# A change to a kernel

A Trainium2 kernel in raw Bass. Each change is traced through the code before it is run; then its result is given, and at the end why.

## The inputs

From the reference program:

~~~python
kernel_name = 'mk_decoder_postln_d1_seqx_r8_24f122'
~~~

The reference program's inputs, by name, type and shape:

~~~text
x: float32 [16, 128, 256]
ctx_512: float32 [16, 128, 64]
L0_attn_Wqkv_w: float32 [288, 256]
L0_attn_Wqkv_b: float32 [288]
L0_attn_out_w: float32 [256, 256]
L0_attn_out_b: float32 [256]
L0_ffn_gate_w: float32 [256, 8]
L0_ffn_base_gate_up: float32 [256, 1024]
L0_ffn_base_down: float32 [512, 256]
L0_ffn_expert_gate_up: float32 [8, 256, 1024]
L0_ffn_expert_down: float32 [8, 512, 256]
~~~

## The kernel

This version passes the check below. Parts that the changes do not touch are left out, as marked.

~~~python
from contextlib import ExitStack
import numpy as np
import concourse.bass as bass
from concourse import mybir
F32 = mybir.dt.float32
F32R = mybir.dt.float32r
BF16 = mybir.dt.bfloat16
ALU = mybir.AluOpType
ACT = mybir.ActivationFunctionType
AX = mybir.AxisListType
# ... lines 11 to 16 stand in the diff
EPS = 1e-5
# ... lines 18 to 24 stand in the diff
SLOTS = SORTED + SORTED % 2
NO_ROW = 8191
TO_128 = 1.5 * 2.0 ** 30
GROUP = 512
TILES = GROUP // P
GROUPS_FIRST = 2
RING = 3
# ... lines 32 to 35 left out
PIECES = HALF // PIECE
ROUTE_COLS = 2 * P + SLOTS + EXPERTS * EXPERTS + PICKS + 1 + EXPERTS
PE_ORDER = [
    ("s_proj", 0, 1), ("c_max", 2, 0), ("s_main", 0, 2), ("s_turn", 0, 3), ("c_max", 3, 0), ("s_res", 0, 1), ("s_main", 1, 2),
    ("c_shift", 0, 0), ("s_max", 0, 3), ("c_sum", 1, -1), ("c_main", 0, 0), ("c_out", 0, -1), ("c_main", 1, 0), ("s_sum", 0, 2),
    ("s_max", 1, 3), ("c_turn", 0, 1), ("c_main", 2, 0), ("s_qkv", 0, 4), ("s_shift", 0, 3), ("c_max", 0, 1), ("x2_logit", 0, -3),
# ... lines 42 to 65 stand in the diff
FIRST_STEP, LAST_STEP = -max(DELTAS), B - 1 - min(DELTAS)
UNROLL = 4
LOOP_FROM = 2 - min(DELTAS)
LOOP_STEPS = (B - max(DELTAS) - LOOP_FROM) // UNROLL * UNROLL
SCORE_USE = {"s_max": ("s_max_read", 2), "s_main": ("s_exp", 2), "c_max": ("c_max_read", 4), "c_main": ("c_exp", 4)}
PROB_USE = {"s_exp": ("s_summed", 1), "c_exp": ("c_summed", 2)}
SUM_USE = {"s_sum": ("s_sum_read", 1), "c_sum": ("c_sum_read", 1)}
MISC_USE = {
    "s_qkv": [("s_qkv_read", 1, 1)],
    "s_turn": [("s_q_read", 2, 1), ("s_q_read", 2, 2), ("s_k_read", 1, 1)],
# ... lines 76 to 82 stand in the diff
    "x2_turn": [("x2_read", 1, 1)],
    "x2_logit": [("x2_logit_read", 1, 1)],
}
class Seq:
    def __init__(self, off, i=None, stride=2):
        self.off, self.i, self.stride = off, i, stride
    def at(self, per, plus=0):
        v = per * self.off + plus
        return v if self.i is None else self.i * (self.stride * per) + v
    def back(self, n):
        return Seq(self.off - n, self.i, self.stride)
    @property
    def odd(self):
        return self.off % 2
    @property
    def exists(self):
        return 0 <= self.off < B if self.i is None else self.off >= 0
def wait(eng, sem, seq, per=1, upto=None):
    assert seq.i is None or seq.exists
    if seq.exists:
        eng.wait_ge(sem, seq.at(per, per if upto is None else upto))
# ... lines 104 to 110 stand in the diff
        n = self._at(stage, unit, part)
        return ((seq.off - self.uses[n][3]) * len(self.uses) + n) % self.slots
    def wait_free(self, eng, sems, stage, unit, seq, part=0):
        n = self._at(stage, unit, part)
        at = (seq.off - self.uses[n][3]) * len(self.uses) + n
        while True:
            at -= self.slots
            step, m = divmod(at, len(self.uses))
            _, _, _, delta, name, per, upto = self.uses[m]
            if step + delta < -2 * len(self.uses):
                return
            before = Seq(step + delta, seq.i, seq.stride)
            assert seq.i is None or before.exists
            if before.exists:
                eng.wait_ge(sems[name], before.at(per, upto))
                return
def rings():
    score, prob, summed, misc = [], [], [], []
    for stage, unit, delta in ACT_ORDER:
# ... lines 130 to 132 left out
    for stage, unit, delta in PE_ORDER:
        if stage in SCORE_USE:
            name, per = SCORE_USE[stage]
            score.append((stage, unit, 0, delta, name, per, unit + 1))
        if stage in SUM_USE and unit == 0:
            name, per = SUM_USE[stage]
# ... lines 139 to 145 stand in the diff
    split = nc.dram_tensor("split_w", (EXPERTS, 4 * PIECES, P, PIECE), F32, kind="Internal").ap()
    with ExitStack() as both:
        def sb(name, shape, dt=F32, scope=both):
            return scope.enter_context(nc.sbuf_tensor(name, shape, dt))
        stream = sb("stream", [P, B, D])
# ... lines 151 to 157 left out
        base_loaded = both.enter_context(nc.semaphore("base_loaded"))
        base_split = both.enter_context(nc.semaphore("base_split"))
        x2_stored = both.enter_context(nc.semaphore("x2_stored"))
        split_stored = [both.enter_context(nc.semaphore(f"split_stored{p}")) for p in range(2)]
# ... lines 162 to 166 left out
def attention(nc, x, xT, ctx, ctxT, wqkvT, bqkv, woT, bo, consts, stream, ident, eps, base_gu, base_down,
              gate_w, gate, base_hi, base_lo, base_dn, base_loaded, base_split, expert_w, split, split_stored, xT2, x2, x2_stored,
              logits):
    score_ring, prob_ring, sum_ring, misc_ring = rings()
    with ExitStack() as scope:
        def sb(name, shape, dt=F32):
            return scope.enter_context(nc.sbuf_tensor(name, shape, dt))
# ... lines 174 to 180 stand in the diff
        mask_qk, mask_kq = sb("mask_qk", [P, 4, P], BF16), sb("mask_kq", [P, 4, P], BF16)
        blk_s, blk_c = cst[:, 3 * P:3 * P + 2], cst[:, 3 * P + 2:3 * P + 6]
        neg_s, neg_c = cst[0:32, 3 * P + 6:3 * P + 14], cst[0:32, 3 * P + 14:3 * P + 22]
        raw_wqkv, raw_wo = sb("raw_wqkv", [P, 2, QKV]), sb("raw_wo", [P, 2, D])
# ... lines 185 to 194 stand in the diff
        k_s = two("k_s", [P, 2, S], F32R)
        v_s = two("v_s", [P, 32])
        max_s = sb("max_s", [P, 32])
        sumT_s = sb("sumT_s", [P, 512])
# ... lines 199 to 205 stand in the diff
        k_c = two("k_c", [P, 2, 4, S], F32R)
        v_c = two("v_c", [P, 2 * 144])
        max_c = sb("max_c", [P, 32])
        sumT_c = sb("sumT_c", [P, 512])
        rden_c = sb("rden_c", [P, 32])
        ctx_c = sb("ctx_c", [P, D])
# ... lines 212 to 231 stand in the diff
        def f32(ap):
            return ap.bitcast(F32)
        def value_places(v):
            return v[:].rearrange("p (a c) -> p a c", a=2)[:, :, 0:128].rearrange("p a (j s) -> p a j s", j=4)
        def run(eng, order, stages):
            def step(s, i=None):
                for stage, unit, delta in order:
                    seq = Seq(s + delta, i, UNROLL)
                    if seq.exists:
                        stages[stage](seq, unit)
            for s in range(FIRST_STEP, LAST_STEP + 1):
                step(s)
        def wait_loaded(eng, sems, seq, loads=1):
            v = 16 * loads * (seq.off // 2 + 1)
            eng.wait_ge(sems[seq.odd], v if seq.i is None else seq.i * (8 * loads * seq.stride) + v)
        block = scope.enter_context(nc.Block())
        @block.sync
        def _(sp):
            sp.dma_start(raw_wqkv[:], wqkvT.rearrange("(k p) n -> p k n", p=P)).then_inc(sem["weights_loaded"], 16)
            sp.dma_start(cst[:], consts[:, 0:CONST_COLS]).then_inc(sem["consts_loaded"], 16)
            sp.dma_start(b_qkv[:], bqkv.partition_broadcast(P)).then_inc(sem["weights_loaded"], 16)
            def load_wo():
                sp.dma_start(raw_wo[:], woT.rearrange("(k p) n -> p k n", p=P)).then_inc(wo_loaded, 16)
                sp.dma_start(b_o[:], bo.partition_broadcast(P)).then_inc(wo_loaded, 16)
            def load_xT(seq, unit):
                tokens = bass.ds(seq.at(S), S)
                wait(sp, sem["xT_split"], seq.back(2))
                sp.dma_start(xT_in[seq.odd][:], xT.rearrange("(k p) t -> p k t", p=P)[:, :, tokens])\
# ... lines 260 to 269 stand in the diff
                wait(sp, sem["ctx_v_set"], seq.back(2))
                sp.dma_start(ctxT_in[seq.odd][:], ctxT[:, :, tokens]).then_inc(ctx_loaded[seq.odd], 16)
                sp.dma_start(ctx_in[seq.odd][:], ctx[tokens, :]).then_inc(ctx_loaded[seq.odd], 16)
            def load_base(seq, unit):
                if seq.off == 0:
                    sp.dma_start(raw_base[:], base_gu.rearrange("(k p) n -> p k n", p=P)).then_inc(base_loaded, 16)
                    sp.dma_start(base_dn[:], base_down.rearrange("(k p) n -> p k n", p=P)).then_inc(base_loaded, 16)
                    sp.dma_start(gate[:], gate_w.rearrange("(k p) n -> p k n", p=P)).then_inc(base_loaded, 16)
            def load_w(seq, unit):
                wait(sp, sem["w_low"], seq.back(2), 3)
                sp.dma_start(raw_w[seq.odd][:], expert_w[seq.off]).then_inc(w_loaded[seq.odd], 16)
            def store_w(seq, unit):
                wait(sp, sem["w_low"], seq, 3)
                for part in range(2):
                    at = PIECES * (2 * part + seq.odd)
                    sp.dma_start(split[seq.off // 2, at:at + PIECES].rearrange("c p n -> p c n"),
                                 f32(halves[seq.odd][:, part, :]).rearrange("p (c n) -> p c n", n=PIECE)).then_inc(split_stored[seq.odd], 16)
# ... lines 287 to 293 stand in the diff
        @block.gpsimd
        def _(pool):
            for p in range(2):
                pool.memset(v_s[p][:], 0.0)
                zero = pool.memset(v_c[p][:], 0.0)
            zero.then_inc(sem["values_set"], 1)
            pool.wait_ge(sem["values_set"], 1)
            for p in range(2):
                pool.memset(v_s[p][:, HD:HD + 1], 1.0)
# ... lines 303 to 314 stand in the diff
                    pool.wait_ge(base_loaded, 48)
                if k in (0, 1):
# ... lines 317 to 329 stand in the diff
                wait(pool, sem["c_main_full"], seq.back(2), 4)
                for a in range(2):
                    ins = pool.tensor_tensor(
# ... lines 333 to 339 stand in the diff
                p = seq.odd
                wait_loaded(act, ctx_loaded, seq, 2)
                wait(act, sem["ctx_k_set"], seq.back(1))
                act.copy(k_split[:], ctxT_in[p][:]).then_inc(sem["ctx_k_hi"], 1)
            def c_values(seq, unit):
                p = seq.odd
                wait_loaded(act, ctx_loaded, seq, 2)
                wait(act, sem["c_summed"], seq.back(2), 2)
# ... lines 348 to 359 stand in the diff
                wait(act, sem["s_qkv_read"], seq)
                wait(act, sem["s_k_full"], seq.back(1))
                wait(act, sem["s_summed"], seq.back(2))
                q = qkv[:, 0:D].rearrange("p (n c) -> p n c", c=32)
                act.copy(rows_s[:, 0:8, 0:32], q)
                act.copy(rows_s[:, 0:8, 64:96], q)
                act.copy(rows_s[:, 8, 0:64].rearrange("p (r d) -> p r d", d=HD), qkv[:, D:D + HD].unsqueeze(1).broadcast_to([P, 4, HD]))
                act.copy(v_s[p][:, 0:HD], qkv[:, D + HD:QKV]).then_inc(sem["s_rows_hi"], 1)
            def s_turn(seq, unit):
                wait(act, sem["s_main_full"], seq.back(2), 2)
                for u in range(2):
                    n = misc_ring.slot("s_turn", 0, seq, u)
# ... lines 372 to 377 stand in the diff
                prob_ring.wait_free(act, sem, stage, unit, seq)
                act.activation(prob[:, m, :], scores[:, n, :], ACT.Exp, scale=scale).then_inc(sem[exped], 1)
            def s_exp(seq, unit):
                exp_unit("s_exp", "s_main", unit, seq, 2, SCALE_S, "s_main_full", "s_exp")
            def c_exp(seq, unit):
                exp_unit("c_exp", "c_main", unit, seq, 4, SCALE_X, "c_main_full", "c_exp")
            def s_read(seq, unit):
                n = sum_ring.slot("s_sum", 0, seq)
                wait(act, sem["s_summed"], seq)
                wait(act, sem["s_out_full"], seq.back(1))
                act.copy(sumT_s[:], sums[:, n, :]).then_inc(sem["s_sum_read"], 1)
            def c_read(seq, a):
                n = sum_ring.slot("c_sum", 0, seq)
                wait(act, sem["c_summed"], seq, 2)
                wait(act, sem["c_out_full"], seq.back(1))
                act.copy(sumT_c[:], sums[:, n, :]).then_inc(sem["c_sum_read"], 1)
            def s_proj(seq, unit):
                n = misc_ring.slot("s_proj", 0, seq)
                wait(act, sem["s_ctx_full"], seq)
                wait(act, sem["s_res_full"], seq.back(1))
                act.copy(ctxT_hi[:], misc[:, n, 0:2 * S].rearrange("p (k t) -> p k t", k=2)).then_inc(sem["s_ctx_hi"], 1)
# ... lines 399 to 410 left out
            def c_log(seq, unit):
# ... lines 412 to 414 left out
            def c_rows(seq, unit):
                wait(act, sem["x1_set"], seq)
                wait(act, sem["c_q_full"], seq.back(1), 2)
                for part in (0, 2):
                    for a in range(2):
                        ins = act.copy(
# ... lines 421 to 423 left out
            def c_turn(seq, unit):
# ... lines 425 to 430 left out
            def w_high(seq, unit):
                p, n = seq.odd, HALF // 2
                wait_loaded(act, w_loaded, seq)
                if unit == 0 and seq.off >= 2:
                    wait_loaded(act, split_stored, seq.back(2), 2)
                act.copy(halves[p][:, 0, n * unit:n * unit + n], raw_w[p][:, n * unit:n * unit + n]).then_inc(sem["w_high"], 1)
            def x2_logit(seq, unit):
                n = misc_ring.slot("x2_logit", 0, seq)
                wait(act, sem["x2_logit"], seq)
                act.copy(logits[:, seq.off, :], misc[:, n, 0:EXPERTS]).then_inc(sem["x2_logit_read"], 1)
            def x2_read(seq, unit):
                n = misc_ring.slot("x2_turn", 0, seq)
                wait(act, sem["x2_turned"], seq)
                act.copy(xT2[:, :, S * seq.off:S * seq.off + S], misc[:, n, 0:2 * S].rearrange("p (k t) -> p k t", k=2))\
                    .then_inc(sem["x2_read"], 1)
            act.preload_act_table_set("natural_log_exp_and_others")
            act.wait_ge(sem["weights_loaded"], 32)
# ... lines 448 to 454 stand in the diff
        def _(dve):
            dve.memset(max_s[:], 0.0)
            dve.memset(eps[:], EPS).then_inc(sem["tables"], 1)
            dve.wait_ge(sem["consts_loaded"], 16)
            dve.tensor_copy(ident_r[:], cst[:, 0:P]).then_inc(sem["tables"], 1)
            dve.wait_ge(sem["w_hi"], 1)
            dve.tensor_tensor(wqkv_lo[:], raw_wqkv[:], f32(wqkv_hi[:]), ALU.subtract).then_inc(sem["w_split"], 1)
# ... lines 462 to 465 left out
            for p in range(2):
                dve.tensor_copy(k_s[p][96:128], blk_s[96:128].unsqueeze(2).broadcast_to([32, 2, S]))
                for a in range(2):
                    ins = dve.tensor_copy(k_c[p][96:128, a], blk_c[96:128].unsqueeze(2).broadcast_to([32, 4, S]))
            ins.then_inc(sem["tables"], 1)
            def s_bias(seq, unit):
                n = misc_ring.slot("s_qkv", 0, seq)
                wait(dve, sem["s_qkv_full"], seq)
                wait(dve, sem["s_rows_lo"], seq.back(1))
                dve.tensor_tensor(qkv[:], misc[:, n, 0:QKV], b_qkv[:], ALU.add).then_inc(sem["s_qkv_read"], 1)
            def s_rows(seq, unit):
                wait(dve, sem["s_rows_hi"], seq)
                dve.tensor_tensor(rows_s[:, 0:8, 32:64], qkv[:, 0:D].rearrange("p (n c) -> p n c", c=32),
                                  f32(rows_s[:, 0:8, 0:32]), ALU.subtract)
                dve.tensor_tensor(rows_s[:, 8, 64:96].rearrange("p (r d) -> p r d", d=HD),
# ... lines 481 to 492 stand in the diff
                if unit == 0:
                    wait(dve, sem[shifted], seq.back(1))
                dve.tensor_reduce(out_[:, 8 * unit:8 * unit + 8], scores[:, n, :].rearrange("p (h k) -> p h k", k=S),
                                  AX.X, ALU.max).then_inc(sem[read], 1)
            def s_max(seq, unit):
                row_max("s_max", unit, seq, 2, "s_max_full", "s_max_read", max_s, "s_shift_full")
            def c_max(seq, unit):
                row_max("c_max", unit, seq, 4, "c_max_full", "c_max_read", max_c, "c_shift_full")
            def shift_rows(stage, seq, q, neg, full, read):
                n = misc_ring.slot(stage, 0, seq)
                wait(dve, sem[full], seq)
                dve.tensor_tensor(q[seq.odd][96:128], misc[0:32, n, 0:S].unsqueeze(1).broadcast_to([32, 8, S]),
                                  neg.unsqueeze(2).broadcast_to([32, 8, S]), ALU.mult).then_inc(sem[read], 1)
            def s_shift(seq, unit):
                shift_rows("s_shift", seq, q_s, neg_s, "s_shift_full", "s_shift_read")
            def c_shift(seq, unit):
                shift_rows("c_shift", seq, q_c, neg_c, "c_shift_full", "c_shift_read")
            def s_den(seq, unit):
                n = misc_ring.slot("s_out", 0, seq)
                wait(dve, sem["s_out_full"], seq)
                wait(dve, sem["s_ctx"], seq.back(1))
                dve.reciprocal(rden_s[:], misc[:, n, :].rearrange("p (m s) -> p m s", s=32)[:, :, HD:HD + 1].squeeze(2))\
                    .then_inc(sem["s_den_set"], 1)
            def s_out(seq, unit):
                n = misc_ring.slot("s_out", 0, seq)
                part = misc[:, n, :].rearrange("p (i h b s) -> p i h b s", i=4, h=2, b=2)
                wait(dve, sem["s_den_set"], seq)
                wait(dve, sem["s_ctx_full"], seq.back(2))
                for g in range(2):
                    ins = dve.tensor_tensor(ctx_s[seq.odd][:, P * g:P * g + P].rearrange("p (i b d) -> p i b d", i=4, b=2),
                                            part[:, :, g, :, 0:HD],
                                            rden_s[:].rearrange("p (i h b) -> p i h b", i=4, h=2)[:, :, g, :].unsqueeze(3)
                                            .broadcast_to([P, 4, 2, HD]), ALU.mult)
                ins.then_inc(sem["s_ctx"], 1)
            def s_proj(seq, unit):
                n = misc_ring.slot("s_proj", 0, seq)
# ... lines 529 to 555 stand in the diff
                dve.memset(norm[k]["t"][:, 0:1], 0.0)
                dve.bn_aggr(norm[k]["mv"][:], norm[k]["stats"][:]).then_inc(sem[f"{k}_mv"], 1)
            def newton(k, seq, unit):
                r, t, mv, done = norm[k]["r"], norm[k]["t"], norm[k]["mv"], sem[f"{k}_newton"]
                if unit == 0:
                    wait(dve, sem[f"{k}_rsqrt0"], seq)
# ... lines 562 to 582 stand in the diff
                dve.tensor_tensor(k_split[64:96], ctxT_in[p][64:96], f32(k_split[64:96]), ALU.subtract).then_inc(sem["ctx_k_lo"], 1)
            def c_rows(seq, unit):
                wait(dve, sem["c_rows_hi"], seq)
                for a in range(2):
                    ins = dve.tensor_tensor(
# ... lines 588 to 590 left out
                ins.then_inc(sem["c_rows_lo"], 1)
            def w_low(seq, third):
                p, n = seq.odd, HALF // 3
                if third == 0:
                    wait(dve, sem["w_high"], seq, 2)
                dve.tensor_tensor(halves[p][:, 1, n * third:n * third + n], raw_w[p][:, n * third:n * third + n],
                                  f32(halves[p][:, 0, n * third:n * third + n]), ALU.subtract).then_inc(sem["w_low"], 1)
            def c_den(seq, unit):
# ... lines 599 to 603 left out
            def c_out(seq, unit):
                n = misc_ring.slot("c_out", 0, seq)
                part = misc[:, n, :].rearrange("p (g j a s) -> p g j a s", g=4, j=4, a=2)
                wait(dve, sem["c_den_set"], seq)
                wait(dve, sem["c_res"], seq.back(1))
                for a in range(2):
                    ins = dve.tensor_tensor(
                        ctx_c[:, P * a:P * a + P].rearrange("p (j g d) -> p g j d", j=4, g=4), part[:, :, :, a, 0:XD],
                        rden_c[:].rearrange("p (g j a) -> p g j a", g=4, j=4)[:, :, :, a].unsqueeze(3).broadcast_to([P, 4, 4, XD]),
                        ALU.mult)
                ins.then_inc(sem["c_ctx"], 1)
            def c_res(seq, unit):
                wait(dve, sem["c_ctx"], seq)
# ... lines 617 to 631 stand in the diff
            def three(out_, a_hi, a_lo, w_hi, w_lo, first, last):
                pe.matmul(out_, a_hi, w_hi, start=first, stop=False)
# ... lines 634 to 640 stand in the diff
                    mm = three(misc[:, n, 0:QKV], xT_hi[p][:, k, :], xT_lo[p][:, k, :], wqkv_hi[:, k, :], wqkv_lo[:, k, :],
                               k == 0, k == 1)
                mm.then_inc(sem["s_qkv_full"], 1)
            def s_turn(seq, unit):
                wait(pe, sem["s_rows_lo"], seq)
                if seq.i is None and seq.off == 0:
                    pe.wait_ge(sem["tables"], 3)
                for u in range(2):
                    n = misc_ring.slot("s_turn", 0, seq, u)
                    misc_ring.wait_free(pe, sem, "s_turn", 0, seq, u)
                    for j in range(4):
                        mm = pe.transpose(misc[0:96, n, S * j:S * j + S].bitcast(F32R), rows_s[:, 4 * u + j, :], ident_r[:])
                    mm.then_inc(sem["s_q_full"], 1)
                n = misc_ring.slot("s_turn", 0, seq, 2)
                misc_ring.wait_free(pe, sem, "s_turn", 0, seq, 2)
                pe.transpose(misc[0:96, n, 0:S].bitcast(F32R), rows_s[:, 8, :], ident_r[:]).then_inc(sem["s_k_full"], 1)
            def s_max(seq, unit):
                p, n = seq.odd, score_ring.slot("s_max", unit, seq)
                wait(pe, sem["s_q_read"], seq, 2, unit + 1)
                wait(pe, sem["s_k_read"], seq)
                score_ring.wait_free(pe, sem, "s_max", unit, seq)
                for bank in range(2):
                    at = 512 * bank
# ... lines 664 to 673 left out
            def s_shift(seq, unit):
                shift("s_shift", seq, max_s, "s_max_read", 2, "s_shift_full")
            def c_shift(seq, unit):
                shift("c_shift", seq, max_c, "c_max_read", 4, "c_shift_full")
            def s_main(seq, b):
# ... lines 679 to 681 left out
                for bank in range(2):
                    at = 512 * bank
# ... lines 684 to 686 left out
                mm.then_inc(sem["s_main_full"], 1)
            def s_sum(seq, unit):
                p, n = seq.odd, sum_ring.slot("s_sum", 0, seq)
                wait(pe, sem["s_exp"], seq, 2)
                wait(pe, sem["s_rows_hi"], seq)
                sum_ring.wait_free(pe, sem, "s_sum", 0, seq)
                for h in range(2):
                    for b in range(2):
                        at = 64 * h + 32 * b
# ... lines 696 to 698 left out
            def turn_sums(stage, seq, unit, source, read, full):
                n = misc_ring.slot(stage, unit, seq)
                wait(pe, sem[read], seq)
                misc_ring.wait_free(pe, sem, stage, unit, seq)
# ... lines 703 to 705 left out
            def s_out(seq, b):
                turn_sums("s_out", seq, b, sumT_s, "s_sum_read", "s_out_full")
            def c_out(seq, a):
                turn_sums("c_out", seq, a, sumT_c, "c_sum_read", "c_out_full")
            def s_proj(seq, unit):
                n = misc_ring.slot("s_proj", 0, seq)
                wait(pe, sem["s_ctx"], seq)
                misc_ring.wait_free(pe, sem, "s_proj", 0, seq)
                for k in range(2):
# ... lines 715 to 729 stand in the diff
                    n = misc_ring.slot("c_turn", 0, seq, u)
                    misc_ring.wait_free(pe, sem, "c_turn", 0, seq, u)
                    for j in range(4):
                        mm = pe.transpose(misc[0:96, n, S * j:S * j + S].bitcast(F32R), rows_c[:, 4 * u + j, :], ident_r[:])
                    mm.then_inc(sem["c_q_full"], 1)
            def c_max(seq, unit):
# ... lines 736 to 738 left out
                score_ring.wait_free(pe, sem, "c_max", unit, seq)
# ... lines 740 to 753 left out
                wait(pe, sem["c_exp"], seq, 4, 2 * a + 2)
# ... lines 755 to 764 left out
                wait(pe, sem["x2_set"], seq)
# ... lines 766 to 771 left out
                wait(pe, sem["x2_read"], seq)
# ... lines 773 to 779 left out
            run(pe, PE_ORDER, dict(s_qkv=s_qkv, s_turn=s_turn, s_max=s_max, s_shift=s_shift, s_main=s_main, s_sum=s_sum, s_out=s_out,
                         s_proj=s_proj, s_res=s_res, c_turn=c_turn, c_max=c_max, c_shift=c_shift, c_main=c_main,
                         c_sum=c_sum, c_out=c_out, x2_turn=x2_turn, x2_logit=x2_logit))
def experts(nc, split, split_stored, routing, x2, x2_stored, shared, stream, xT2, eps, ident, logits, base_hi, base_lo, base_dn,
            base_loaded, base_split, out):
    with ExitStack() as scope:
        def sb(name, shape, dt=F32):
            return scope.enter_context(nc.sbuf_tensor(name, shape, dt))
        def two(name, shape, dt=F32):
            return [sb(f"{name}{p}", shape, dt) for p in range(2)]
        def three(name, shape, dt=F32):
            return [sb(f"{name}{p}", shape, dt) for p in range(3)]
# ... lines 792 to 800 left out
        cst = sb("route_cst", [P, ROUTE_COLS])
        earlier = cst[:, 0:P]
        lanes = cst[:, P:2 * P]
        starts = cst[:, 2 * P:2 * P + SLOTS]
        at = 2 * P + SLOTS
        before = cst[:, at:at + EXPERTS * EXPERTS].rearrange("p (n m) -> p n m", m=EXPERTS)
# ... lines 807 to 832 left out
        slot = {n: sb(f"found_{n}", [P, SLOTS]) for n in "lane id none".split()}
# ... lines 834 to 838 left out
        stats, mv = sb("stats", [P, B, 6]), sb("mv", [P, B, 2])
# ... lines 840 to 843 left out
        sem = {n: scope.enter_context(nc.semaphore("b_" + n)) for n in names}
# ... lines 845 to 851 left out
        uses = sum(base_uses[:GROUPS_FIRST], []) + [("sorted", j, 0) for j in range(SORTED)] + sum(base_uses[GROUPS_FIRST:], [])
        outs = [("base", t) for t in range(TILES * GROUPS_FIRST)] + [("sorted", j) for j in range(SORTED)] +\
            [("base", t) for t in range(TILES * GROUPS_FIRST, B)]
        FIRST_OUTS = TILES * GROUPS_FIRST
# ... lines 856 to 869 left out
        def f32(ap):
            return ap.bitcast(F32)
# ... lines 872 to 876 left out
        def _(sp):
# ... lines 878 to 888 left out
            for e in range(RING, EXPERTS):
                done = sp.value_load(free_after[0:1, e - RING:e - RING + 1], min_val=FIRST_OUTS, max_val=FIRST_OUTS + SORTED)
# ... lines 891 to 938 left out
        def _(act):
# ... lines 940 to 982 left out
            for n, (a, b) in enumerate(NORM_PARTS):
# ... lines 984 to 988 left out
                for t in range(a, HALVES[n]):
                    ins = act.activation(stream[:, t, :], stream[:, t, :], ACT.Identity, bias=shift[:, t:t + 1], scale=rstd[:, t:t + 1])
# ... lines 991 to 993 left out
        def _(dve):
            done = [0]
# ... lines 996 to 1107 left out
                        .then_inc(sem["summed"], 1)
                    dve.wait_ge(sem["summed"], CHOICES * t + c + 1)
# ... lines 1110 to 1115 left out
            def variance(n):
                a, b = NORM_PARTS[n]
                dve.wait_ge(sem["aggr"], b)
                for t in range(a, b):
                    ins = dve.bn_aggr(mv[:, t, :], stats[:, t, :])
# ... lines 1121 to 1130 left out
            def scale(n, a, b):
                for t in range(a, b):
                    ins = dve.tensor_scalar(stream[:, t, :], stream[:, t, :], mv[:, t, 0:1], rstd[:, t:t + 1], ALU.subtract, ALU.mult)
# ... lines 1134 to 1205 left out
        def _(pe):
# ... lines 1207 to 1232 left out
            def base_half(g, c, h):
                u, at = use_of("base", g, c), INNER * h + P * c
# ... lines 1235 to 1296 left out
            def outer(j):
                o = outs.index(("sorted", j))
                into = y_bank(o)
                def w(part, c):
                    at = 2 * INNER + D * (c % 2)
# ... lines 1302 to 1345 left out
def constants():
# ... lines 1347 to 1351 left out
    at = 3 * P
    for b in range(2):
        c[:, at + b] = np.where(r < 96, r % 32 // HD == b, (r < 96 + HEADS) & (r % 2 == b))
    for j in range(4):
        c[:, at + 2 + j] = np.where(r < 96, r % 32 // XD == j, r % 4 == j)
# ... lines 1357 to 1362 stand in the diff
    parts = [
        (p[:, None] < p[None, :]),
        np.tile(p, (P, 1)),
        np.tile(P * np.arange(SLOTS), (P, 1)),
# ... lines 1367 to 1395 left out
~~~

## The check

Each version is built for the chip and then run in the instruction-level simulator with its race detector on. The run must end, and the outputs must be finite and agree with the reference within bounds. A version can fail by a data race, a semaphore race, a deadlock, NaN or inf, wrong values, a read of memory that it has not written, or a refusal by the build. The simulator fills memory that was never written with NaN and refuses most reads of bytes that still belong to an earlier tile.

## Change 1, to the kernel above

~~~diff
--- before.py
+++ after.py
@@ -11,6 +11,7 @@
 B, S, D = 16, 128, 256
 HEADS, HD = 16, 16
 XKV, XG, XD = 8, 4, 8
+XT_BUFS = 4
 INNER, EXPERTS = 512, 8
 P = 128
 QKV = D + 2 * HD
@@ -18,7 +19,7 @@
 MASKED = -1e30
 SCALE_S = float(HD) ** -0.5
 SCALE_X = float(XD) ** -0.5
-CONST_COLS = 3 * P + 22
+CONST_COLS = 4 * P + 22
 CHOICES = 2
 PICKS = CHOICES * B
 SORTED = (CHOICES * B * S + EXPERTS * (P - 1)) // P
@@ -42,24 +43,23 @@
     ("c_sum", 0, 0), ("c_main", 3, 0), ("s_out", 0, 2), ("x2_turn", 0, -2), ("c_max", 1, 1),
 ]
 ACT_ORDER = [
-    ("s_proj", 0, 1), ("x2_read", 0, -3), ("c_values", 0, 0), ("s_turn", 0, 3), ("s_exp", 0, 2), ("c_log", 0, -2),
+    ("s_proj", 0, 1), ("x2_read", 0, -3), ("c_values", 0, 0), ("s_turn", 0, 3), ("s_keys", 0, 3), ("s_exp", 0, 2), ("c_log", 0, -2),
     ("c_rsqrt", 0, -2), ("s_split", 0, 4), ("s_exp", 1, 2), ("s_log", 0, 1), ("s_rsqrt", 0, 1), ("c_keys", 0, 2),
-    ("c_read", 0, -1), ("c_exp", 0, 0), ("c_rows", 0, 1), ("c_exp", 1, 0), ("c_turn", 0, 1), ("c_exp", 2, 0), ("w_high", 0, 2),
+    ("c_read", 0, -1), ("c_exp", 0, 0), ("s_ln", 0, 1), ("c_rows", 0, 1), ("c_exp", 1, 0), ("c_turn", 0, 1), ("c_exp", 2, 0), ("c_ln", 0, -2), ("w_high", 0, 2),
     ("s_read", 0, 2), ("x2_logit", 0, -3), ("w_high", 1, 2), ("s_rows", 0, 4), ("c_exp", 3, 0),
 ]
 DVE_ORDER = [
     ("w_low", 2, 0), ("s_den", 0, 1), ("s_out", 0, 1), ("c_max", 1, 0), ("s_rows", 0, 3), ("s_proj", 0, 1), ("c_max", 2, 0),
-    ("c_stats", 0, -2), ("c_keys", 0, 1), ("s_turn", 0, 3), ("c_aggr", 0, -2), ("c_max", 3, 0), ("s_res", 0, 1),
-    ("c_newton", 0, -2), ("s_stats", 0, 1), ("c_newton", 1, -2), ("s_aggr", 0, 1), ("c_shift", 0, 0), ("s_newton", 0, 1),
-    ("s_max", 0, 3), ("s_newton", 1, 1), ("c_newton", 2, -2), ("s_newton", 2, 1), ("s_ln", 0, 1), ("w_low", 0, 1),
-    ("c_den", 0, -1), ("c_ln", 0, -2), ("c_rows", 0, 1), ("c_out", 0, -1), ("s_max", 1, 3), ("c_res", 0, -1), ("w_low", 1, 1),
+    ("c_stats", 0, -2), ("c_keys", 0, 1), ("c_aggr", 0, -2), ("c_max", 3, 0),     ("c_newton", 0, -2), ("s_stats", 0, 1), ("c_newton", 1, -2), ("s_aggr", 0, 1), ("c_shift", 0, 0), ("s_newton", 0, 1),
+    ("s_max", 0, 3), ("s_newton", 1, 1), ("c_newton", 2, -2), ("s_newton", 2, 1), ("s_newton", 3, 1), ("w_low", 0, 1),
+    ("c_den", 0, -1), ("c_newton", 3, -2), ("c_rows", 0, 1), ("c_out", 0, -1), ("s_max", 1, 3), ("c_res", 0, -1), ("w_low", 1, 1),
     ("s_bias", 0, 4), ("s_shift", 0, 3), ("c_max", 0, 1),
 ]
 POOL_ORDER = [
-    ("base_split", 0, -3), ("c_keys", 0, -2), ("x_bias", 0, -1), ("s_split", 0, 1),
+    ("base_split", 0, -3), ("c_keys", 0, -2), ("s_split", 0, 1),
 ]
 SP_ORDER = [
-    ("load_xT", 0, 4), ("load_ctx", 0, 2), ("load_base", 0, 2), ("load_x", 0, 2), ("store_w", 0, 0), ("load_w", 0, 3),
+    ("load_xT", 0, 4), ("load_ctx", 0, 2), ("load_base", 0, 2), ("store_w", 0, 0), ("load_w", 0, 3),
     ("store_x2", 0, -2),
 ]
 DELTAS = [d for order in (PE_ORDER, ACT_ORDER, DVE_ORDER, POOL_ORDER, SP_ORDER) for _, _, d in order]
@@ -76,7 +76,6 @@
     "s_shift": [("s_shift_read", 1, 1)],
     "s_out": [("s_ctx", 1, 1)],
     "s_proj": [("s_ctx_read", 1, 1)],
-    "s_res": [("s_res_read", 1, 1)],
     "c_turn": [("c_q_read", 2, 1), ("c_q_read", 2, 2)],
     "c_shift": [("c_shift_read", 1, 1)],
     "c_out": [("c_ctx", 1, 1)],
@@ -104,7 +103,7 @@
 class Ring:
     def __init__(self, slots, uses):
         self.slots, self.uses = slots, uses
-        assert 2 * len(uses) % slots == 0
+        assert slots > 0
     def _at(self, stage, unit, part):
         return next(n for n, u in enumerate(self.uses) if u[:3] == (stage, unit, part))
     def slot(self, stage, unit, seq, part=0):
@@ -139,7 +138,7 @@
             summed.append((stage, unit, 0, delta, name, per, 1))
         for part, (name, per, upto) in enumerate(MISC_USE.get(stage, [])):
             misc.append((stage, unit, part, delta, name, per, unit + 1 if upto is None else upto))
-    return Ring(2, score), Ring(4, prob), Ring(2, summed), Ring(2, misc)
+    return Ring(2, score), Ring(4, prob), Ring(1, summed), Ring(2, misc)
 def decoder_layer(nc, x, xT, ctx, ctxT, wqkvT, bqkv, woT, bo, gate_w, base_gu, base_down, expert_w, consts, routing, out):
     x2 = nc.dram_tensor("x2", (B * S, D), F32, kind="Internal").ap()
     shared = nc.dram_tensor("chosen_y", (CHOICES * B * S, D), F32, kind="Internal").ap()
@@ -174,7 +173,8 @@
         def two(name, shape, dt=F32):
             return [sb(f"{name}{p}", shape, dt) for p in range(2)]
         scores = scope.enter_context(nc.psum_tensor("scores", [P, 2, 1024], F32))
-        sums = scope.enter_context(nc.psum_tensor("sums", [P, 2, 512], F32))
+        sums = scope.enter_context(nc.psum_tensor("sums", [P, 1, 512], F32))
+        pre1 = scope.enter_context(nc.psum_tensor("pre1", [P, 512], F32))
         misc = scope.enter_context(nc.psum_tensor("misc", [P, 2, 512], F32))
         cst = sb("cst", [P, CONST_COLS])
         ident_r, ident_b = sb("ident_r", [P, P], F32R), sb("ident_b", [P, P], BF16)
@@ -185,10 +185,10 @@
         wqkv_hi, wqkv_lo = sb("wqkv_hi", [P, 2, QKV], F32R), sb("wqkv_lo", [P, 2, QKV], F32R)
         wo_hi, wo_lo = sb("wo_hi", [P, 2, D], F32R), sb("wo_lo", [P, 2, D], F32R)
         b_qkv, b_o = sb("b_qkv", [P, QKV]), sb("b_o", [P, D])
-        xT_in, x_in = two("xT_in", [P, 2, S]), two("x_in", [P, D])
+        b_o_rows, two_rows = sb("b_o_rows", [P, D], F32R), sb("two_rows", [P, P], F32R)
+        xT_in = two("xT_in", [P, 2, S])
         ctxT_in, ctx_in = two("ctxT_in", [96, 2, S]), two("ctx_in", [P, XKV * XD])
-        xT_hi, xT_lo = two("xT_hi", [P, 2, S], F32R), two("xT_lo", [P, 2, S], F32R)
-        x_bias = two("x_bias", [P, D])
+        xT_hi, xT_lo = ([sb(f"{n}{p}", [P, 2, S], F32R) for p in range(XT_BUFS)] for n in ("xT_hi", "xT_lo"))
         qkv = sb("qkv", [P, QKV])
         rows_s = sb("rows_s", [P, 9, 96], F32R)
         q_s = two("q_s", [P, 8, S], F32R)
@@ -199,7 +199,7 @@
         rden_s = sb("rden_s", [P, 16])
         ctx_s = two("ctx_s", [P, D])
         ctxT_hi, ctxT_lo = sb("ctxT_hi", [P, 2, S], F32R), sb("ctxT_lo", [P, 2, S], F32R)
-        pre1, x1 = two("pre1_", [P, D]), [sb(f"x1_{p}", [P, D]) for p in range(UNROLL)]
+        x1 = [sb(f"x1_{p}", [P, D]) for p in range(UNROLL)]
         rows_c = sb("rows_c", [P, 8, 96], F32R)
         q_c = two("q_c", [P, 8, S], F32R)
         k_split = sb("k_split", [96, 2, S], F32R)
@@ -212,20 +212,19 @@
         pre2 = two("pre2_", [P, D])
         prob = sb("prob", [P, 4, 1024])
         norm = {k: dict(stats=sb(f"stats_{k}", [P, 6]), mv=sb(f"mv_{k}", [P, 2]), ln=sb(f"ln_{k}", [P, 1]),
-                        r=sb(f"r_{k}", [P, 1]), t=sb(f"t_{k}", [P, 3])) for k in "sc"}
+                        r=sb(f"r_{k}", [P, 1]), t=sb(f"t_{k}", [P, 4])) for k in "sc"}
         raw_base = sb("raw_base", [P, 2, 2 * INNER])
         raw_w, halves = two("raw_w", [P, HALF]), two("halves", [P, 2, HALF], F32R)
         names = """w_high w_low x2_turned x2_read x2_logit x2_logit_read base_high consts_loaded weights_loaded w_hi w_split wo_split tables values_set
-            xT_hi_set xT_split x_biased s_qkv_full s_qkv_read s_rows_hi s_rows_lo s_q_full s_q_read s_k_full s_k_read
+            xT_hi_set xT_split s_qkv_full s_qkv_read s_rows_hi s_rows_lo s_q_full s_q_read s_k_full s_k_read
             s_max_full s_max_read s_shift_full s_shift_read s_main_full s_exp s_summed s_sum_read
-            s_out_full s_den_set s_ctx s_ctx_full s_ctx_hi s_ctx_read s_res_full s_res_read s_stats s_mv s_ln s_rsqrt0
+            s_out_full s_den_set s_ctx s_ctx_full s_ctx_hi s_ctx_read s_res_full s_stats s_mv s_ln s_rsqrt0
             s_newton x1_set
             ctx_k_hi ctx_k_lo ctx_k_set ctx_v_set c_rows_hi c_rows_lo c_q_full c_q_read c_max_full c_max_read c_shift_full
             c_shift_read c_main_full c_exp c_summed c_sum_read c_out_full c_den_set c_ctx c_res
             c_stats c_mv c_ln c_rsqrt0 c_newton x2_set""".split()
         sem = {n: scope.enter_context(nc.semaphore(n)) for n in names}
         xT_loaded = [scope.enter_context(nc.semaphore(f"xT_loaded{p}")) for p in range(2)]
-        x_loaded = [scope.enter_context(nc.semaphore(f"x_loaded{p}")) for p in range(2)]
         ctx_loaded = [scope.enter_context(nc.semaphore(f"ctx_loaded{p}")) for p in range(2)]
         w_loaded = [scope.enter_context(nc.semaphore(f"w_loaded{p}")) for p in range(2)]
         wo_loaded = scope.enter_context(nc.semaphore("wo_loaded"))
@@ -260,10 +259,6 @@
                     .then_inc(xT_loaded[seq.odd], 16)
                 if seq.i is None and seq.off == 0:
                     load_wo()
-            def load_x(seq, unit):
-                tokens = bass.ds(seq.at(S), S)
-                wait(sp, sem["x_biased"], seq.back(2))
-                sp.dma_start(x_in[seq.odd][:], x[tokens, :]).then_inc(x_loaded[seq.odd], 16)
             def load_ctx(seq, unit):
                 tokens = bass.ds(seq.at(S), S)
                 wait(sp, sem["ctx_k_lo"], seq.back(2))
@@ -287,7 +282,7 @@
             def store_x2(seq, unit):
                 wait(sp, sem["x2_set"], seq)
                 sp.dma_start(x2[S * seq.off:S * seq.off + S, :], stream[:, seq.off, :]).then_inc(x2_stored, 16)
-            run(sp, SP_ORDER, dict(load_xT=load_xT, load_x=load_x, load_ctx=load_ctx, load_base=load_base, load_w=load_w, store_w=store_w,
+            run(sp, SP_ORDER, dict(load_xT=load_xT, load_ctx=load_ctx, load_base=load_base, load_w=load_w, store_w=store_w,
                                    store_x2=store_x2))
             for p in range(2):
                 sp.wait_ge(split_stored[p], 32 * EXPERTS)
@@ -303,12 +298,14 @@
                 one = pool.memset(value_places(v_c[p])[:, :, :, XD:XD + 1], 1.0)
             one.then_inc(sem["values_set"], 1)
             def s_split(seq, unit):
-                p = seq.odd
+                n = seq.off % XT_BUFS
                 wait(pool, sem["xT_hi_set"], seq)
-                pool.tensor_tensor(xT_lo[p][:], xT_in[p][:], f32(xT_hi[p][:]), ALU.subtract).then_inc(sem["xT_split"], 1)
+                pool.tensor_tensor(xT_lo[n][:], xT_in[seq.odd][:], f32(xT_hi[n][:]), ALU.subtract).then_inc(sem["xT_split"], 1)
                 if seq.i is None and seq.off == 0:
                     pool.wait_ge(sem["w_hi"], 2)
                     pool.tensor_tensor(wo_lo[:], raw_wo[:], f32(wo_hi[:]), ALU.subtract).then_inc(sem["wo_split"], 1)
+                    pool.wait_ge(sem["wo_split"], 1)
+                    pool.tensor_tensor(b_o_rows[64:P], b_o[64:P], f32(b_o_rows[64:P]), ALU.subtract).then_inc(sem["wo_split"], 1)
             def split_base(seq, unit):
                 k = seq.off - 1
                 if k == 0:
@@ -317,13 +314,6 @@
                     pool.tensor_copy(base_hi[:, k, :], raw_base[:, k, :]).then_inc(sem["base_high"], 1)
                     pool.wait_ge(sem["base_high"], k + 1)
                     pool.tensor_tensor(base_lo[:, k, :], raw_base[:, k, :], f32(base_hi[:, k, :]), ALU.subtract).then_inc(base_split, 1)
-            def bias(seq, unit):
-                p = seq.odd
-                wait_loaded(pool, x_loaded, seq)
-                if seq.i is None and seq.off == 0:
-                    pool.wait_ge(wo_loaded, 32)
-                wait(pool, sem["s_res_read"], seq.back(2))
-                pool.tensor_tensor(x_bias[p][:], x_in[p][:], b_o[:], ALU.add).then_inc(sem["x_biased"], 1)
             def c_keys(seq, unit):
                 p = seq.odd
                 wait(pool, sem["ctx_k_lo"], seq)
@@ -333,7 +323,7 @@
                         k_c[p][0:96, a], f32(k_split[:, a, :]).unsqueeze(1).broadcast_to([96, 4, S]),
                         blk_c[0:96].unsqueeze(2).broadcast_to([96, 4, S]), ALU.mult)
                 ins.then_inc(sem["ctx_k_set"], 1)
-            run(pool, POOL_ORDER, dict(s_split=s_split, x_bias=bias, c_keys=c_keys, base_split=split_base))
+            run(pool, POOL_ORDER, dict(s_split=s_split, c_keys=c_keys, base_split=split_base))
         @block.scalar
         def _(act):
             def c_keys(seq, unit):
@@ -348,12 +338,14 @@
                 act.copy(value_places(v_c[p])[:, :, :, 0:XD],
                          ctx_in[p][:].rearrange("p (a j d) -> p a j d", a=2, j=4)).then_inc(sem["ctx_v_set"], 1)
             def s_split(seq, unit):
-                p = seq.odd
                 wait_loaded(act, xT_loaded, seq)
-                wait(act, sem["s_qkv_full"], seq.back(2))
-                act.copy(xT_hi[p][:], xT_in[p][:]).then_inc(sem["xT_hi_set"], 1)
+                wait(act, sem["s_res_full"], seq.back(XT_BUFS))
+                act.copy(xT_hi[seq.off % XT_BUFS][:], xT_in[seq.odd][:]).then_inc(sem["xT_hi_set"], 1)
                 if seq.i is None and seq.off == 0:
                     act.wait_ge(wo_loaded, 32)
+                    act.wait_ge(sem["consts_loaded"], 16)
+                    act.copy(two_rows[:], cst[:, 3 * P + 22:])
+                    act.copy(b_o_rows[:], b_o[:])
                     act.copy(wo_hi[:], raw_wo[:]).then_inc(sem["w_hi"], 1)
             def s_rows(seq, unit):
                 p = seq.odd
@@ -372,6 +364,24 @@
                     wait(act, sem["s_q_full"], seq, 2, u + 1)
                     act.copy(q_s[seq.odd][0:96, 4 * u:4 * u + 4, :], misc[0:96, n, :].rearrange("p (n t) -> p n t", n=4))\
                         .then_inc(sem["s_q_read"], 1)
+            def s_keys(seq, unit):
+                n = misc_ring.slot("s_turn", 0, seq, 2)
+                wait(act, sem["s_k_full"], seq)
+                wait(act, sem["s_main_full"], seq.back(2), 2)
+                for b in range(2):
+                    ins = act.activation(k_s[seq.odd][0:96, b, :], misc[0:96, n, 0:S], ACT.Identity, scale=blk_s[0:96, b:b + 1])
+                ins.then_inc(sem["s_k_read"], 1)
+            def normalize(k, out_, pre):
+                t = norm[k]["t"]
+                return act.activation(out_, pre, ACT.Identity, bias=t[:, 3:4], scale=t[:, 2:3])
+            def s_ln(seq, unit):
+                wait(act, sem["s_newton"], seq, 4)
+                if seq.off >= UNROLL:
+                    wait(act, sem["c_res"], seq.back(UNROLL))
+                normalize("s", x1[seq.off % UNROLL][:], pre1[:, 0:D]).then_inc(sem["x1_set"], 1)
+            def c_ln(seq, unit):
+                wait(act, sem["c_newton"], seq, 4)
+                normalize("c", stream[:, seq.off, :], pre2[seq.odd][:]).then_inc(sem["x2_set"], 1)
             def exp_unit(stage, scores_stage, unit, seq, per, scale, full, exped):
                 n, m = score_ring.slot(scores_stage, unit, seq), prob_ring.slot(stage, unit, seq)
                 wait(act, sem[full], seq, per, unit + 1)
@@ -448,7 +458,7 @@
             act.copy(wqkv_hi[:], raw_wqkv[:]).then_inc(sem["w_hi"], 1)
             act.wait_ge(sem["tables"], 1)
             act.wait_ge(sem["values_set"], 2)
-            run(act, ACT_ORDER, dict(s_split=s_split, s_rows=s_rows, s_turn=s_turn, s_exp=s_exp, s_read=s_read,
+            run(act, ACT_ORDER, dict(s_keys=s_keys, s_ln=s_ln, c_ln=c_ln, s_split=s_split, s_rows=s_rows, s_turn=s_turn, s_exp=s_exp, s_read=s_read,
                                      s_proj=s_proj, s_log=s_log, s_rsqrt=s_rsqrt, c_keys=c_keys, c_values=c_values, c_rows=c_rows,
                                      c_turn=c_turn, c_exp=c_exp, c_read=c_read, c_log=c_log, c_rsqrt=c_rsqrt, x2_read=x2_read, w_high=w_high, x2_logit=x2_logit))
         @block.vector
@@ -481,12 +491,6 @@
                                   qkv[:, D:D + HD].unsqueeze(1).broadcast_to([P, 2, HD]),
                                   f32(rows_s[:, 8, 0:32]).rearrange("p (r d) -> p r d", d=HD), ALU.subtract)\
                     .then_inc(sem["s_rows_lo"], 1)
-            def s_turn(seq, unit):
-                n = misc_ring.slot("s_turn", 0, seq, 2)
-                wait(dve, sem["s_k_full"], seq)
-                wait(dve, sem["s_main_full"], seq.back(2), 2)
-                dve.tensor_tensor(k_s[seq.odd][0:96], misc[0:96, n, 0:S].unsqueeze(1).broadcast_to([96, 2, S]),
-                                  blk_s[0:96].unsqueeze(2).broadcast_to([96, 2, S]), ALU.mult).then_inc(sem["s_k_read"], 1)
             def row_max(stage, unit, seq, per, full, read, out_, shifted):
                 n = score_ring.slot(stage, unit, seq)
                 wait(dve, sem[full], seq, per, unit + 1)
@@ -529,27 +533,21 @@
                 wait(dve, sem["s_ctx_hi"], seq)
                 dve.tensor_tensor(ctxT_lo[:], misc[:, n, 0:2 * S].rearrange("p (k t) -> p k t", k=2), f32(ctxT_hi[:]),
                                   ALU.subtract).then_inc(sem["s_ctx_read"], 1)
-            def s_res(seq, unit):
-                n = misc_ring.slot("s_res", 0, seq)
+            def s_stats(seq, unit):
                 wait(dve, sem["s_res_full"], seq)
-                wait(dve, sem["x_biased"], seq)
-                wait(dve, sem["x1_set"], seq.back(2))
-                dve.tensor_tensor(pre1[seq.odd][:], misc[:, n, 0:D], x_bias[seq.odd][:], ALU.add).then_inc(sem["s_res_read"], 1)
-            def s_stats(seq, unit):
-                wait(dve, sem["s_res_read"], seq)
-                stats("s", seq, pre1[seq.odd])
+                stats("s", seq, pre1[:, 0:D])
             def c_stats(seq, unit):
                 wait(dve, sem["c_res"], seq)
-                stats("c", seq, pre2[seq.odd])
+                stats("c", seq, pre2[seq.odd][:])
             def stats(k, seq, pre):
                 wait(dve, sem[f"{k}_mv"], seq.back(1))
-                dve.bn_stats(norm[k]["stats"][:], pre[:]).then_inc(sem[f"{k}_stats"], 1)
+                dve.bn_stats(norm[k]["stats"][:], pre).then_inc(sem[f"{k}_stats"], 1)
             def s_aggr(seq, unit):
                 mean_var("s", seq)
             def c_aggr(seq, unit):
                 mean_var("c", seq)
             def mean_var(k, seq):
-                wait(dve, sem[f"{k}_newton"], seq.back(1), 3)
+                wait(dve, sem[f"{k}_newton"], seq.back(1), 4)
                 wait(dve, sem[f"{k}_ln"], seq.back(1))
                 wait(dve, sem["x1_set" if k == "s" else "x2_set"], seq.back(1))
                 wait(dve, sem[f"{k}_stats"], seq)
@@ -562,21 +560,18 @@
                     wait(dve, sem["x1_set" if k == "s" else "x2_set"], seq.back(1))
                     dve.tensor_scalar(t[:, 0:1], mv[:, 1:2], EPS, r[:], ALU.add, ALU.mult).then_inc(done, 1)
                 elif unit == 1:
-                    wait(dve, done, seq, 3, 1)
+                    wait(dve, done, seq, 4, 1)
                     dve.tensor_scalar(t[:, 1:2], t[:, 0:1], r[:], -0.5, ALU.mult, ALU.mult).then_inc(done, 1)
+                elif unit == 2:
+                    wait(dve, done, seq, 4, 2)
+                    dve.scalar_tensor_tensor(t[:, 2:3], t[:, 1:2], 1.5, r[:], ALU.add, ALU.mult).then_inc(done, 1)
                 else:
-                    wait(dve, done, seq, 3, 2)
-                    dve.scalar_tensor_tensor(t[:, 2:3], t[:, 1:2], 1.5, r[:], ALU.add, ALU.mult).then_inc(done, 1)
+                    wait(dve, done, seq, 4, 3)
+                    dve.tensor_scalar(t[:, 3:4], mv[:, 0:1], t[:, 2:3], -1.0, ALU.mult, ALU.mult).then_inc(done, 1)
             def s_newton(seq, unit):
                 newton("s", seq, unit)
             def c_newton(seq, unit):
                 newton("c", seq, unit)
-            def s_ln(seq, unit):
-                wait(dve, sem["s_newton"], seq, 3)
-                if seq.i is not None or seq.off >= UNROLL:
-                    wait(dve, sem["c_res"], seq.back(UNROLL))
-                dve.tensor_scalar(x1[seq.off % UNROLL][:], pre1[seq.odd][:], norm["s"]["mv"][:, 0:1], norm["s"]["t"][:, 2:3],
-                                  ALU.subtract, ALU.mult).then_inc(sem["x1_set"], 1)
             def c_keys(seq, unit):
                 p = seq.odd
                 wait(dve, sem["ctx_k_hi"], seq)
@@ -617,15 +612,11 @@
                 wait(dve, sem["x1_set"], seq)
                 wait(dve, sem["x2_set"], seq.back(2))
                 dve.tensor_tensor(pre2[seq.odd][:], ctx_c[:], x1[seq.off % UNROLL][:], ALU.add).then_inc(sem["c_res"], 1)
-            def c_ln(seq, unit):
-                wait(dve, sem["c_newton"], seq, 3)
-                dve.tensor_scalar(stream[:, bass.ds(seq.at(1), 1), :].squeeze(1), pre2[seq.odd][:], norm["c"]["mv"][:, 0:1],
-                                  norm["c"]["t"][:, 2:3], ALU.subtract, ALU.mult).then_inc(sem["x2_set"], 1)
             dve.wait_ge(sem["values_set"], 2)
             dve.wait_ge(sem["weights_loaded"], 32)
-            run(dve, DVE_ORDER, dict(s_bias=s_bias, s_rows=s_rows, s_turn=s_turn, s_max=s_max, s_shift=s_shift, s_out=s_out,
-                                     s_proj=s_proj, s_res=s_res, s_ln=s_ln, c_keys=c_keys, c_rows=c_rows, c_max=c_max,
-                                     c_shift=c_shift, c_out=c_out, c_res=c_res, c_ln=c_ln, s_den=s_den, c_den=c_den, s_stats=s_stats,
+            run(dve, DVE_ORDER, dict(s_bias=s_bias, s_rows=s_rows, s_max=s_max, s_shift=s_shift, s_out=s_out,
+                                     s_proj=s_proj, c_keys=c_keys, c_rows=c_rows, c_max=c_max,
+                                     c_shift=c_shift, c_out=c_out, c_res=c_res, s_den=s_den, c_den=c_den, s_stats=s_stats,
                                      c_stats=c_stats, s_aggr=s_aggr, c_aggr=c_aggr, s_newton=s_newton, c_newton=c_newton, w_low=w_low))
         @block.tensor
         def _(pe):
@@ -634,7 +625,7 @@
                 pe.matmul(out_, a_hi, w_lo, start=False, stop=False)
                 return pe.matmul(out_, a_lo, w_hi, start=False, stop=last)
             def s_qkv(seq, unit):
-                p, n = seq.odd, misc_ring.slot("s_qkv", 0, seq)
+                p, n = seq.off % XT_BUFS, misc_ring.slot("s_qkv", 0, seq)
                 wait(pe, sem["xT_split"], seq)
                 misc_ring.wait_free(pe, sem, "s_qkv", 0, seq)
                 for k in range(2):
@@ -715,15 +706,17 @@
                     mm = pe.transpose(misc[:, n, S * k:S * k + S], ctx_s[seq.odd][:, P * k:P * k + P], ident[:])
                 mm.then_inc(sem["s_ctx_full"], 1)
             def s_res(seq, unit):
-                n = misc_ring.slot("s_res", 0, seq)
+                xn = seq.off % XT_BUFS
                 wait(pe, sem["s_ctx_read"], seq)
-                if seq.i is None and seq.off == 0:
-                    pe.wait_ge(sem["wo_split"], 1)
-                misc_ring.wait_free(pe, sem, "s_res", 0, seq)
+                if seq.off == 0:
+                    pe.wait_ge(sem["wo_split"], 2)
+                wait(pe, sem["x1_set"], seq.back(1))
                 for k in range(2):
-                    mm = three(misc[:, n, 0:D], ctxT_hi[:, k, :], ctxT_lo[:, k, :], wo_hi[:, k, :], wo_lo[:, k, :],
-                               k == 0, k == 1)
-                mm.then_inc(sem["s_res_full"], 1)
+                    three(pre1[:, 0:D], ctxT_hi[:, k, :], ctxT_lo[:, k, :], wo_hi[:, k, :], wo_lo[:, k, :], k == 0, False)
+                for k in range(2):
+                    for part in (xT_hi, xT_lo):
+                        pe.matmul(pre1[:, P * k:P * k + P], part[xn][:, k, :], ident_r[:], start=False, stop=False)
+                pe.matmul(pre1[:, 0:D], two_rows[:], b_o_rows[:], start=False, stop=True).then_inc(sem["s_res_full"], 1)
             def c_turn(seq, unit):
                 wait(pe, sem["c_rows_lo"], seq)
                 for u in range(2):
@@ -1357,6 +1350,7 @@
     for n in range(8):
         c[0:32, at + 6 + n] = -1.0 * ((r[:32] < HEADS) & (r[:32] // 2 == n))
         c[0:32, at + 14 + n] = -1.0 * (r[:32] // 4 == n)
+    c[[0, 64], at + 22:] = 1.0
     return c
 def routing_constants():
     p, e = np.arange(P), np.arange(EXPERTS)
~~~

### Trace

1. Hunks in order.
- `XT_BUFS = 4`; `CONST_COLS` grows from 406 to 534.
- ACT_ORDER gains `s_keys` (delta 3), `s_ln` (1), `c_ln` (-2). DVE_ORDER loses `s_turn`, `s_res`, `s_ln`, `c_ln` and gains newton unit 3. `x_bias` and `load_x` go.
- `s_res` leaves MISC_USE; the Ring assert is relaxed; the sum ring has 1 slot.
- PSUM: `sums` is one bank, new `pre1` [P, 512].
- SBUF: new `b_o_rows`, `two_rows` (F32R), four `xT_hi`/`xT_lo`, `t` has 4 columns; semaphores `x_biased`, `s_res_read`, `x_loaded` go.
- Pool `s_split`: new index, a second `wo_split` increment on `b_o_rows[64:P]`.
- ACT `s_split`: waits `s_res_full` back 4, fills `two_rows`, `b_o_rows`. New `s_keys`, `s_ln`, `c_ln`.
- DVE: `s_stats` reads PSUM `pre1`; newton counts 4 per sequence.
- PE `s_res` accumulates projection, x and bias into `pre1`.
- `constants`: rows 0 and 64 of the last 128 columns are 1.0.

2. PSUM space. `scores` 4 banks, `sums` 1, `pre1` 1, `misc` 2: 8 banks of 8. SBUF per partition gains 4×1024 (xT), 1024, 512, 512 (`cst`) and loses 3×2048 (`x_in`, `x_bias`, old `pre1`): net 0, apart from 8 bytes of `t`.

3. Misc ring order. PE uses per step: s_proj(1), s_turn×3(3), c_shift(0), c_out(-1), c_turn×2(1), s_qkv(4), s_shift(3), x2_logit(-3), s_out(2), x2_turn(-2). That is 13 uses, previously 14. The slot is `(step*13 + n) % 2`, so parity alternates with the step. `run` is unrolled in Python (`i` is None) and every reader calls the same `slot`, so both sides agree. `wait_free` waits on the use two places back.

4. New predecessors after removing `s_res`. c_shift (n=4) now waits on s_turn part 1 (`s_q_read` 2, ACT `s_turn`). c_out (n=5) waits on s_turn part 2 (`s_k_read`, ACT `s_keys`). Both readers stand early in the ACT step and need only PE `s_turn` and `s_main_full` back 2 (delta 1, finished last step). c_turn part 0 still waits on c_shift. The wrap is unchanged: s_proj on s_out, s_turn 0 on x2_turn. At the edges `wait_free` walks back by two to the last existing use of the same slot; at step -4 only s_qkv (n=8) exists, at step 18 only x2_logit. No cycle arises here.

5. Can two engines touch one misc bank? `s_keys` reads the slot of part 2; the next PE write there is c_out, behind `s_k_read`, which `ins` increments after both activations. The PSUM page of the Trainium skill states the ScalarE queue is strict FIFO. `k_s[0:96]` is overwritten after `s_main_full` back 2, value 2·(seq-1), and PE `s_max` still waits `s_k_read`.

6. Sum ring with one slot. PE order in step t: c_sum unit 1 (seq t-1), s_sum (t+2), c_sum unit 0 (t). Uses: [s_sum, c_sum]. s_sum(t+2) has at=2t, predecessor 2t-1: c_sum seq t-1, wait `c_sum_read` ≥ t. ACT `c_read`(t-1) comes mid-step, needs `c_summed` 2 from c_sum unit 1, which PE issues before s_sum. c_sum unit 0 (t) waits `s_sum_read` ≥ t+3; ACT `s_read`(t+2) needs `s_summed` and sits before `c_exp` 3. The ACT stages ahead of it need PE c_main 0..2 and c_turn, all earlier than c_sum 0 in PE order; c_sum a=0 needs `c_exp` 2a+2 = 2, given before. The open c group spans c_sum 0 (t) to c_sum 1 (step t+1) with no s_sum between, so no `start` clears its bits. The c_sum body is left out.

7. `pre1` hazards. PE `s_res`(q) waits `x1_set` ≥ q, the ACT `s_ln`(q-1) read. The DVE `bn_stats`(q-1) read precedes it through `s_stats`, `s_mv`, `s_rsqrt0`, `s_newton` ≥ 4q. DVE reads after `s_res_full` ≥ q+1; ACT reads after `s_newton` ≥ 4(q+1), hence after the DVE read. No two engines overlap in the bank. `ctxT_lo`(q+1) is written after `s_ctx_hi`, which waits `s_res_full` back 1.

8. `pre1` values. The first matmul has `start=True` over columns 0:256, all others accumulate. `part[xn][:, k, :]` is [features, tokens]; its transpose times `ident_r` gives x[token, 128k..], hi plus lo. `two_rows` has ones in partitions 0 and 64, so the last matmul adds `b_o_rows[0] + b_o_rows[64]`: hi plus (b_o − hi) = b_o. `cst[:, 406:]` is 128 columns, matching [P, P]. Both operands are F32R and written as F32R by ACT or Pool. All 128 partitions of `b_o_rows` are written by the ACT copy. The line allocating `c` is left out, as is the `consts` declaration.

9. One-time setup ordering. ACT: waits `wo_loaded` 32 and `consts_loaded` 16, copies `two_rows`, `b_o_rows`, then `wo_hi` increments `w_hi` to 2. On the FIFO ScalarE queue that increment follows the two earlier copies. Pool waits `w_hi` ≥ 2, then `wo_split` ≥ 1, then rewrites `b_o_rows[64:P]` elementwise, inputs both starting at partition 64. PE waits `wo_split` ≥ 2 at seq 0. `ident_r` is covered by `tables` ≥ 3 in `s_turn`(0), step -3, before `s_res`(0) at step -1.

10. xT buffers. ACT `s_split`(q) writes slot q%4 after `s_res_full` ≥ q-3, the last reader `s_res`(q-4); `s_qkv`(q-4) is an earlier matmul, and the tensor-engine page states matmuls complete in program order. q=0..3: no wait, fresh slots. q=4 (step 0): needs `s_res`(0) of step -1. q=15: value 12, slot 3. Pool writes `xT_lo` after `xT_hi_set`, so inherits the wait. `xT_in` reuse still hangs on `xT_split` back 2.

11. Removed waits. `x_biased` and `s_res_read` guarded deleted buffers, and `s_res_read` also the misc slot that `s_res` no longer uses. The old DVE `s_ln`/`c_ln` were on the same queue as their DVE consumers; now DVE `c_res` waits `x1_set` seq and `x2_set` back 2, DVE `c_rows` goes through `c_rows_hi`, ACT `c_rows` waits `x1_set`. `x1` slot reuse: `c_res` back 4 transitively covers both `c_rows` reads of q-4.

12. Newton. Waits are 4q+1, 4q+2, 4q+3; `mean_var` waits 4q and `x1_set`/`x2_set` back 1, so `t[:, 2:4]` is not rewritten under ACT. x·rstd − mean·rstd equals the former result. `t[:, 3:4]` is written before its first read.

13. Deadlock through ACT `s_ln`(t+1). It needs DVE `s_newton` 3. DVE stages before that need PE c_max 2/3, s_turn, s_res, c_shift, s_max 0 and ACT `s_rsqrt`, `c_rsqrt`, all ahead of `s_ln`; none needs `c_exp` 1. `c_ln`(t-2) needs `c_newton` 3, behind `c_den`(t-1), which needs PE c_out, `c_read` and `s_keys`: all earlier. `w_low` 0 (t+1) needs `w_high` of the last step. PE x2_turn(t-2) at step end waits `x2_set`, given by `c_ln` after `c_exp` 2; c_main 2 precedes it.

14. Forecast. Banks fit, rings resolve, counts match and no cycle was found. The riskiest new access is the single `sums` bank, closed by `sum_ring.wait_free` on `c_sum_read`/`s_sum_read`; next the `pre1` overwrite, closed by `wait(pe, sem["x1_set"], seq.back(1))`. Residual risk lies in the left-out `c_sum` and `constants` lines and in F32R operand checks at build. A pass is expected.

Verdict before the run: it passes the check (chance of passing: 73 in 100).

### Result

The version failed with a data race.

~~~text
RaceCondition: Serialization hazard (Pool instruction with Q7 core 0 reading SBUF partitions 64-79 then Pool instruction with Q7 core 4 reading SBUF partitions 64-79): the earlier instruction is Pool instruction #16 and engine Pool is only synchronized with Pool instructions through #15 when the current instruction issues; two Q7 cores both reading, or both writing, the same 16 SBUF partitions at the same time can corrupt data and hang the Pool engine (seen on trn2 hardware). Make the Pool engine wait for the earlier instruction's completion before it issues the current one.
Earlier instruction:
I-278 :  PL TensorTensor wait:S[wo_split]>=1 out=[dt.float32r@b_o_rows_set+16384:[[256, 64], [1, 256]]] in=[dt.float32@b_o_set+16384:[[256, 64], [1, 256]], dt.float32@b_o_rows_set+16384:[[256, 64], [1, 256]]] op=AluOpType.subtract  update:S[wo_split]++1
Current instruction:
I-280 :  PL TensorTensor wait:S[xT_hi_set]>=2 out=[dt.float32r@xT_lo1_set:[[256, 128], [1, 256]]] in=[dt.float32@xT_in1_set:[[256, 128], [1, 256]], dt.float32@xT_hi1_set:[[256, 128], [1, 256]]] op=AluOpType.subtract  update:S[xT_split]++1
~~~

## Trying a fix

The message sets two Pool instructions against each other. The earlier one, I-278 (Pool instruction #16), is the added subtraction on `b_o_rows[64:P]`. The current one, I-280, is the `xT_lo1` subtraction, `s_split` of sequence 1. Q7 cores are counted from an operand's start partition, so in I-278 core 0 reads partitions 64-79, while in I-280, starting at partition 0, core 4 reads them. I-278 waits for `wo_split` >= 1, which covers instructions through #15. Its own increment takes `wo_split` to 2, but only PE waits for that. I-280 waits for `xT_hi_set` >= 2, given by ACT independently of I-278. Steps 1 and 9 saw the partition 64 start but not the core shift. The repair must make Pool wait for I-278 before its next instruction; directly behind it, one wait covers every successor. The other printed Pool compute operands start at partition 0.

~~~diff
--- before.py
+++ after.py
@@ -307,4 +307,5 @@
                     pool.wait_ge(sem["wo_split"], 1)
                     pool.tensor_tensor(b_o_rows[64:P], b_o[64:P], f32(b_o_rows[64:P]), ALU.subtract).then_inc(sem["wo_split"], 1)
+                    pool.wait_ge(sem["wo_split"], 2)
             def split_base(seq, unit):
                 k = seq.off - 1
~~~

`wo_split` reaches 2 only when the partition 64 subtraction completes, so no later Pool instruction can overlap it with shifted cores. The subtraction before it is already covered by the wait for 1. The new wait depends only on Pool's own issued instruction, so it closes no cycle, and PE's count of 2 stays right. The run stopped early, however: a hidden fault in the `pre1` accumulation, the one-slot sum ring or the new ACT stages remains possible. Chance of passing: 82 in 100.

The patched version passed the check.

The run confirms that the added wait on `wo_split` removes the reported hazard and that no second fault shows in the check; the patched version was not run on a chip. The patch cures the fault: Pool cannot issue its next instruction before the partition 64 subtraction has completed. It gives up only that one-time overlap and keeps every part of the change. The try's "must" is too strong: doing the partition 64 subtraction on another engine would also take it out of the hazard, though no run here tests that.

## Why change 1 failed

The rule comes from the message: two Q7 cores must not both read, or both write, the same 16 partitions at one time. The Trainium skill, "GPSIMD Engine Reference", says that consecutive Pool instructions are no barrier between cores. Before change 1 the printed Pool compute operands all started at partition 0, so each slice likely stayed with one core. The message reports corruption and hangs seen on trn2 hardware; this kernel was not run on a chip.

The trace in hindsight. Step 9 stopped short at "then rewrites `b_o_rows[64:P]` elementwise, inputs both starting at partition 64." That sentence is true, but the check around it is incomplete. It checked the wait before the new instruction and PE's `wo_split` ≥ 2 after it, and never looked at the next instruction on Pool. It did not ask whether Pool work on disjoint tensors needs an order. The printed code showed the warning sign: this is the only printed Pool compute instruction whose operands do not start at partition 0. POOL_ORDER puts `s_split` of sequence 1 next, since `c_keys` and `base_split` have negative sequence numbers then, and its one wait is on an ACT semaphore. Step 10 visited that `xT_lo` write but checked only buffer reuse. Step 14 therefore ranked the `sums` bank and `pre1` as riskiest, and its forecast of a pass was false; both stand unchanged in the patched version. The trace named no second fault.

To carry over. When a Pool compute instruction's operands start at a different partition from those of an earlier one that may still be running, work out which Q7 core serves each 16 partitions in both. Where two different cores would both read, or both write, the same 16 partitions, check that Pool waits for the earlier instruction's completion before it issues the later one. This holds on both sides of a new instruction, and even when the two touch different tensors.
